# A change to a kernel

A Trainium2 kernel in raw Bass. Each change is traced through the code before it is run; then its result is given, and at the end why.

## The inputs

From the reference program:

~~~python
kernel_name = 'mk_recurrent_d1_jaxref_r4_9e49bf'
~~~

The reference program's inputs, by name, type and shape:

~~~text
L0_attn_hidden_states: float32 [4, 512, 512]
L0_attn_slope_rate: float32 [16, 1, 1]
L0_attn_w_qkv: float32 [6144, 512]
L0_attn_w_gate: float32 [2048, 512]
L0_attn_w_out: float32 [512, 2048]
L0_attn_norm_w: float32 [2048]
L0_ffn_router_weight: float32 [64, 512]
L0_ffn_router_bias: float32 [64]
L0_ffn_expert_bias: float32 [64, 512]
~~~

## The kernel

This version passes the check below.

~~~python
from contextlib import ExitStack
import numpy as np
import concourse.bass as bass
from concourse import mybir
ALU = mybir.AluOpType
ACT = mybir.ActivationFunctionType
F32 = mybir.dt.float32
F32R = mybir.dt.float32r
AX = mybir.AxisListType.X
P = 128
B, N, H = 4, 512, 512
NH, HD = 16, 128
KT = H // P
PAIRS = NH // 2
E = 64
TOP = 8
NX = 6
TAKEN = -3e38
WARM = 3
LN_EPS = 1e-5
RMS_EPS = 1e-6
QK0, VV, QK1, GG, OO = range(5)
QK = (QK0, QK1)
C = 2 * P
PART = 33
ROW = P + 8 * PART
class Lane:
    def __init__(self, sem):
        self.sem, self.count, self.queue, self.known = sem, 0, [], {}
    def wait_list(self, after):
        need = {}
        for ev in after:
            lane, v, _ = ev
            if self.known.get(lane, 0) >= v:
                continue
            if any(o is not ev and o[2].get(lane, 0) >= v and (o[0], o[1]) != (lane, v) for o in after):
                continue
            need[lane] = max(need.get(lane, 0), v)
        for lane, v, known in after:
            for k, kv in known.items():
                if self.known.get(k, 0) < kv:
                    self.known[k] = kv
            if self.known.get(lane, 0) < v:
                self.known[lane] = v
        return [(lane.sem, v) for lane, v in need.items()]
    def do(self, make, *after, mark=True):
        self.queue.append((self.wait_list([a for a in after if a]), make, (self.sem, 1) if mark else None))
        if not mark:
            return None
        self.count += 1
        known = dict(self.known)
        known[self] = self.count
        return (self, self.count, known)
    def dma(self, port, out, in_, *after):
        def make(eng):
            return eng.dma_start(out, in_)
        self.queue.append((self.wait_list([a for a in after if a]), make, (port.sem, 16)))
        port.count += 16
        known = dict(self.known)
        known[port] = port.count
        return (port, port.count, known)
    def play(self, eng):
        for waits, make, inc in self.queue:
            for sem, v in waits:
                eng.wait_ge(sem, v)
            ins = make(eng)
            if inc:
                ins.then_inc(*inc)
class Port:
    def __init__(self, sem):
        self.sem, self.count = sem, 0
class Ring:
    def __init__(self, n):
        self.free = [(i, ()) for i in range(n)]
    def take(self):
        return self.free.pop(0)
    def give(self, i, *evs):
        self.free.append((i, evs))
def build(nc, x, w, slope, norm_w, rw, rb, eb, ident_in, steps_in, out):
    gscr = nc.dram_tensor("gscr", (B * N, H), F32, kind="Internal").ap()
    dscr = nc.dram_tensor("dscr", (NH, ROW), F32, kind="Internal").ap()
    dtab = nc.dram_tensor("dtab", (NH, P, N), F32, kind="Internal").ap()
    with ExitStack() as ctx:
        def sb(name, shape, dt=F32):
            return ctx.enter_context(nc.sbuf_tensor(name, shape, dt))
        def sem(name):
            return ctx.enter_context(nc.semaphore(name))
        xh, xl = sb("xh", [P, 3, KT, N], F32R), sb("xl", [P, 3, KT, N], F32R)
        wh, wl = sb("wh", [P, 5, 1024], F32R), sb("wl", [P, 5, 1024], F32R)
        vh, vl = sb("vh", [P, 4, 256], F32R), sb("vl", [P, 4, 256], F32R)
        qh, ql = sb("qh", [P, N], F32R), sb("ql", [P, N], F32R)
        kh, kl = sb("kh", [P, 2, P], F32R), sb("kl", [P, 2, P], F32R)
        ph, pl = sb("ph", [P, 2, C], F32R), sb("pl", [P, 2, C], F32R)
        dh, dl = sb("dh", [P, 2, C], F32R), sb("dl", [P, 2, C], F32R)
        kvh, kvl = sb("kvh", [P, P], F32R), sb("kvl", [P, P], F32R)
        zh, zl = sb("zh", [P, 2, N], F32R), sb("zl", [P, 2, N], F32R)
        rhl = sb("rhl", [P, KT, 2 * E], F32R)
        eh, el = sb("eh", [P, H], F32R), sb("el", [P, H], F32R)
        whl, wT = sb("whl", [P, 2 * E], F32R), sb("wT", [P, P], F32R)
        qf, kf, vf = sb("qf", [P, N]), sb("kf", [P, N]), sb("vf", [P, 4, 512])
        pf, kt = sb("pf", [P, 2, P]), sb("kt", [P, 2, 2, P])
        raw = sb("raw", [P, 2, 1024])
        T = sb("T", [P, 4, N])
        D = sb("D", [P, 2, 2, N])
        sg = sb("sg", [P, 2, N])
        yacc = sb("yacc", [P, 2, 4, H])
        ss = sb("ss", [P, 2, N])
        sq = sb("sq", [P, 2, N])
        xs = sb("xs", [P, NX, H])
        lg = sb("lg", [P, 4, E])
        ex = sb("ex", [P, 4, E])
        en = sb("en", [P, 4, E])
        rest = sb("rest", [P, E])
        wt = sb("wt", [P, E])
        ident = sb("ident", [P, P])
        ebase = sb("ebase", [P, PART])
        mhalf = sb("mhalf", [P, 4])
        ones = sb("ones", [P, 1])
        dexp = sb("dexp", [P, PART])
        dval = sb("dval", [P, PART])
        dzero = sb("dzero", [NH, P])
        sl = sb("sl", [P, 1])
        nw = sb("nw", [P, NH])
        rbias = sb("rbias", [P, 1])
        st = sb("st", [P, 4, 6])
        mv = sb("mv", [P, 16, 2])
        ve = sb("ve", [P, 16])
        rstd = sb("rstd", [P, 16])
        mx = sb("mx", [P, 4])
        top = sb("top", [P, TOP])
        es = sb("es", [P, 4])
        s8 = sb("s8", [P, 1])
        ra = sb("ra", [P, 16, 2])
        vo = sb("vo", [P, 2, 4])
        ro = sb("ro", [P, 2, 4])
        psR = ctx.enter_context(nc.psum_tensor("psR", [P, 4, 512], F32))
        psS = ctx.enter_context(nc.psum_tensor("psS", [P, 1536], F32))
        psO = ctx.enter_context(nc.psum_tensor("psO", [P, 512], F32))
        pe, act, dve, pool = (Lane(sem(n)) for n in ("pe_done", "act_done", "dve_done", "pool_done"))
        sp = Lane(None)
        xs_port = [Port(sem(f"xs{i}")) for i in range(NX)]
        raw_port = [Port(sem(f"raw{i}")) for i in range(2)]
        d_port = [Port(sem(f"d{i}")) for i in range(2)]
        y_port = [[Port(sem(f"y{i}_{t}")) for t in range(4)] for i in range(2)]
        dscr_port = Port(sem("dscr_w"))
        def once(name, dst, src, *after):
            return sp.dma(Port(sem(name)), dst, src, *after)
        ring = Ring(4)
        tring = Ring(4)
        xring = Ring(NX)
        rring = Ring(2)
        sqring = Ring(2)
        def f32(ap):
            return ap.bitcast(F32)
        def mm(o, l, r, start, stop):
            return lambda e: e.matmul(o, l, r, start=start, stop=stop)
        def group(o, ops, after, then={}):
            for i, (l, r) in enumerate(ops):
                ev = pe.do(mm(o, l, r, i == 0, i == len(ops) - 1), *(after if i == 0 else ()), *then.get(i, ()),
                           mark=i == len(ops) - 1)
            return ev
        ln_ev = {}
        def load_x(tt):
            i, free = xring.take()
            return i, sp.dma(xs_port[i], xs[:, i, :], x[tt * P:(tt + 1) * P, :], *free)
        def moments(tt, i, ld):
            return dve.do(lambda v: v.bn_stats(st[:, tt % 4, :], xs[:, i, :]), ld)
        def spread(tt, e):
            e = dve.do(lambda v: v.bn_aggr(mv[:, tt, :], st[:, tt % 4, :]), e)
            e = dve.do(lambda v: v.tensor_scalar(ve[:, tt:tt + 1], mv[:, tt, 1:2], LN_EPS, None, ALU.add), e)
            ln_ev[tt] = pool.do(lambda g: g.tensor_tensor(rstd[:, tt:tt + 1], ve[:, tt:tt + 1], mhalf[:, 0:1],
                                                          ALU.pow), e, mhalf_ev)
        def stat(tt, i, ld):
            spread(tt, moments(tt, i, ld))
        def normalise(tt, i, ld):
            return dve.do(lambda v: v.tensor_scalar(xs[:, i, :], xs[:, i, :], mv[:, tt, 0:1], rstd[:, tt:tt + 1],
                                                    ALU.subtract, ALU.mult), ld, ln_ev[tt])
        x_ready, x_hi, x_used = {}, {}, {}
        def turn(i, nx, in_psO=False):
            bank, free = (None, o_free[0]) if in_psO else ring.take()
            dst = psO if in_psO else psR[:, bank, :]
            for k in range(KT):
                ev = pe.do(lambda e, k=k: e.transpose(dst[:, k * P:(k + 1) * P], xs[:, i, k * P:(k + 1) * P],
                                                      ident[:, :]), *((nx, ident_ev) + free if k == 0 else ()),
                           mark=k == KT - 1)
            xring.give(i, ev)
            return bank, ev
        def place(tt, bank, ev, slot, prev_use=None):
            t = tt % 4
            src = (psO[:, :] if bank is None else psR[:, bank, :]).rearrange("p (k t) -> p k t", k=KT)
            dh, dl = xh[:, slot, :, t * P:(t + 1) * P], xl[:, slot, :, t * P:(t + 1) * P]
            hi = act.do(lambda a: a.activation(dh, src, ACT.Copy), ev, prev_use)
            lo = dve.do(lambda v: v.tensor_sub(dl, src, f32(dh)), hi)
            if bank is None:
                o_free[0] = (lo,)
            else:
                ring.give(bank, lo)
            x_ready[slot] = x_ready[(slot, t)] = lo
            x_hi[(slot, t)] = hi
        def xpose(tt, i, nx, slot, prev_use=None):
            place(tt, *turn(i, nx), slot, prev_use)
        seq = list(range(PAIRS)) + list(range(PAIRS - 2, -1, -1))
        to_load = [(0, p) for p in (VV, QK0, GG, QK1, OO)]
        to_load += [(wi, p) for wi in range(1, len(seq)) for p in (VV, QK0, GG, QK1, OO)]
        w_ready, w_hi, w_used, loaded = {}, {}, {}, {}
        def load_piece():
            if to_load:
                wi, piece = to_load.pop(0)
                i, free = rring.take()
                loaded[(wi, piece)] = i, sp.dma(raw_port[i], raw[:, i, :], w[seq[wi], piece], *free)
        def split_half(wi, piece, c):
            i, ld = loaded[(wi, piece)]
            cs = slice(c * 512, c * 512 + 512)
            w_hi[(piece, c)] = hi = act.do(lambda e: e.activation(wh[:, piece, cs], raw[:, i, cs], ACT.Copy),
                                           ld, w_used.get(piece))
            w_ready[(piece, c)] = lo = dve.do(
                lambda e: e.tensor_sub(wl[:, piece, cs], raw[:, i, cs], f32(wh[:, piece, cs])), hi)
            if c == 1:
                rring.give(i, lo)
                load_piece()
        def split_piece(wi, piece):
            split_half(wi, piece, 0)
            split_half(wi, piece, 1)
        d_ready, d_used = {}, {}
        dtab_ev = {}
        def spread_decay(p0, p1):
            n = 2 * (p1 - p0)
            port = Port(sem(f"dtab{p0}"))
            for o, (off, step) in enumerate(((P, -1), (P + 1, 0))):
                src = bass.AP(tensor=dscr.tensor, offset=2 * p0 * ROW + off, ap=[[ROW, n], [step, P], [1, C]])
                ev = sp.dma(port, dtab[2 * p0:2 * p1, :, o * C:o * C + C], src, *dscr_ev)
            for p in range(p0, p1):
                dtab_ev[p] = ev
        def load_decay(wi):
            p = seq[wi]
            d_ready[wi] = sp.dma(d_port[wi % 2], D[:, wi % 2, :, :],
                                 dtab[2 * p:2 * p + 2].rearrange("h j t -> j h t"), *d_used.get(wi - 2, ()), dtab_ev[p])
        def project(slot, piece, off):
            bank, free = ring.take()
            ws = [slice(off + k * P, off + (k + 1) * P) for k in range(KT)]
            ops = [(wh[:, piece, ws[k]], xh[:, slot, k, :]) for k in range(KT)]
            ops += [(wh[:, piece, ws[k]], xl[:, slot, k, :]) for k in range(KT)]
            ops += [(wl[:, piece, ws[k]], xh[:, slot, k, :]) for k in range(KT)]
            ev = group(psR[:, bank, :], ops, (x_ready[slot], w_ready[(piece, off // 512)]) + free)
            w_used[piece] = x_used[slot] = ev
            return bank, ev
        owed = []
        def settle():
            while owed:
                owed.pop(0)()
        def silu(bank, ev, dst, src, hi_ap, lo_ap, done):
            t, free = tring.take()
            e = act.do(lambda a: a.activation(T[:, t, :], psR[:, bank, :], ACT.Sigmoid), ev, *free)
            e = dve.do(lambda v: v.tensor_mul(dst, psR[:, bank, :], T[:, t, :]), e)
            ring.give(bank, e)
            tring.give(t, e)
            if done == "q":
                ready["qf"] = e
            settle()
            def split():
                hi = act.do(lambda a: a.activation(hi_ap, src, ACT.Copy), e)
                ready[done] = dve.do(lambda v: v.tensor_sub(lo_ap, src, f32(hi_ap)), hi)
            owed.append(split)
        ready = {}
        def vslot(s, t):
            return s % 2 * 2 + (t >= 2)
        def values(s, t0, slot):
            bank, free = ring.take()
            for j in range(2):
                tk = slice((t0 + j) * P, (t0 + j + 1) * P)
                wv = [slice(k * 256, k * 256 + 256) for k in range(KT)]
                ops = [(xh[:, slot, k, tk], wh[:, VV, wv[k]]) for k in range(KT)]
                ops += [(xh[:, slot, k, tk], wl[:, VV, wv[k]]) for k in range(KT)]
                ops += [(xl[:, slot, k, tk], wh[:, VV, wv[k]]) for k in range(KT)]
                if s == 0 and t0 == j == 0:
                    then = {0: (x_hi[(slot, 0)], w_hi[(VV, 0)]), 2: (w_hi[(VV, 1)],),
                            4: (w_ready[(VV, 1)],), 8: (x_ready[(slot, 0)],)}
                else:
                    then = {0: (x_ready[(slot, t0 + j)], w_ready[(VV, 1)])}
                ev = group(psR[:, bank, j * 256:j * 256 + 256], ops, free if j == 0 else (), then)
            w_used[VV] = x_used[slot] = ev
            i = vslot(s, t0)
            silu(bank, ev, vf[:, i, :], vf[:, i, 0:256], vh[:, i, :], vl[:, i, :], ("v", s, t0 // 2))
        s_free, kt_free, kv_free = [()], [()], [()]
        def scores(u, done):
            for t in range(2):
                turned = pe.do(lambda e, t=t: e.transpose(psS[:, 1024 + t * P:1024 + t * P + P], kf[:, t * P:t * P + P],
                                                          ident[:, :]),
                               *((ready["k"], *kt_free[0]) if t == 0 else ()), mark=t == 1)
            for c in range(2):
                ts = slice(c * C + P, c * C + C)
                last = group(psS[:, 512 + c * P:512 + c * P + P], [(kf[:, ts], qf[:, ts])],
                             (ready["qf"], *s_free[0], *kv_free[0]) if c == 0 else ())
            if u > 0:
                last = state(u - 1, p_ready[u - 1])
            for c in range(2):
                qs = slice(c * C, c * C + C)
                ops = [(kh[:, c, :], qh[:, qs]), (kh[:, c, :], ql[:, qs]), (kl[:, c, :], qh[:, qs])]
                wide = group(psS[:, qs], ops, (done,) if c == 0 else ())
            return wide, last, turned
        def decayed(u, evs, wi, hh):
            wide, last, turned = evs
            tab, ready_d = D[:, wi % 2, hh, :], d_ready[wi]
            for k in range(2):
                end = C - 1 - k * P
                key = act.do(lambda a, k=k, end=end: a.activation(kt[:, u % 2, k, :],
                                                                  psS[:, 1024 + k * P:1024 + k * P + P],
                                                                  ACT.Copy, scale=tab[:, end:end + 1]), turned, ready_d)
            kt_free[0] = (key,)
            t, free = tring.take()
            src = psS[:, 0:512].rearrange("p (c t) -> p c t", c=2)
            dst = T[:, t, :].rearrange("p (c t) -> p c t", c=2)
            e = dve.do(lambda v: v.tensor_mul(dst, src, tab[:, 0:C].unsqueeze(1).to_broadcast([P, 2, C])),
                       wide, ready_d, *free)
            settle()
            hi = act.do(lambda a: a.activation(ph[:, :, :], dst, ACT.Copy), e)
            src_f = psS[:, 512:768].rearrange("p (c t) -> p c t", c=2)
            f = dve.do(lambda v: v.tensor_mul(pf[:, :, :], src_f, tab[:, 0:P].unsqueeze(1).to_broadcast([P, 2, P])),
                       last, *kv_free[0])
            s_free[0] = (f,)
            lo = dve.do(lambda v: v.tensor_sub(pl[:, :, :], dst, f32(ph[:, :, :])), hi)
            tring.give(t, lo)
            t2, free = tring.take()
            q = dve.do(lambda v: v.tensor_mul(T[:, t2, 0:C], qf[:, C:], tab[:, C:2 * C]), *free)
            d_used[wi] = key, q
            hi = act.do(lambda a: a.activation(dh[:, u % 2, :], T[:, t2, 0:C], ACT.Copy), q)
            q = dve.do(lambda v: v.tensor_sub(dl[:, u % 2, :], T[:, t2, 0:C], f32(dh[:, u % 2, :])), hi)
            tring.give(t2, q)
            return {"wide": lo, "last": f, "key": key, "query": q}
        def state(u, done):
            s, hh = divmod(u, 2)
            o = psS[:, 768:896]
            ops = [(kt[:, u % 2, k, :], vf[:, vslot(s, 0), k * 256 + hh * P:k * 256 + hh * P + P]) for k in range(2)]
            ev = group(o, ops, (done["key"], ready[("v", s, 0)]))
            hi = act.do(lambda a: a.activation(kvh[:, :], o, ACT.Copy), ev)
            done["state"] = lo = dve.do(lambda v: v.tensor_sub(kvl[:, :], o, f32(kvh[:, :])), hi)
            kv_free[0] = (lo,)
            return ev
        o_free, sg_free, ss_ev = [()], {}, {}
        def mix_chunks(s, hh, done):
            hs = slice(hh * P, hh * P + P)
            for c in range(2):
                i, qs = vslot(s, 2 * c), slice(c * C, c * C + C)
                ops = [(vh[:, i, hs], ph[:, c, :]), (vl[:, i, hs], ph[:, c, :]), (vh[:, i, hs], pl[:, c, :])]
                for j, (l, r) in enumerate(ops):
                    pe.do(mm(psO[:, qs], l, r, c == 0 and j == 0, False),
                          *((done["wide"], ready[("v", s, c)]) if j == 0 else ()),
                          *(o_free[0] if c == 0 and j == 0 else ()), mark=False)
            for c in range(2):
                i = vslot(s, 2 * c)
                ev = pe.do(mm(psO[:, c * C + P:c * C + C], vf[:, i, 256 + hh * P:256 + hh * P + P], pf[:, c, :],
                              False, False), done["last"], mark=c == 1)
            return ev
        def mix_state(u, done):
            d = u % 2
            ops = [(kvh[:, :], dh[:, d, :]), (kvl[:, :], dh[:, d, :]), (kvh[:, :], dl[:, d, :])]
            for j, (l, r) in enumerate(ops):
                ev = pe.do(mm(psO[:, C:], l, r, False, j == 2), *((done["state"], done["query"]) if j == 0 else ()),
                           mark=j == 2)
            return ev
        def gated(u, s, hh, head, ev, sig, first):
            t, free = tring.take()
            z = dve.do(lambda v: v.scalar_tensor_tensor(T[:, t, :], psO[:, :], nw[:, head:head + 1],
                                                        sg[:, u % 2, :], ALU.mult, ALU.mult),
                       ev, sig, nw_ev, *free)
            sg_free[u] = z
            def split():
                hi = act.do(lambda a: a.activation(zh[:, hh, :], T[:, t, :], ACT.Copy), z)
                ready["z"] = lo = dve.do(lambda v: v.tensor_sub(zl[:, hh, :], T[:, t, :], f32(zh[:, hh, :])), hi)
                tring.give(t, lo)
            settle()
            if u == 2 * S - 1:
                split()
            else:
                owed.append(split)
            j, qfree = sqring.take()
            q = act.do(lambda a: a.activation(sq[:, j, :], psO[:, :], ACT.Square), z, *qfree)
            o_free[0] = (z, q)
            y = s % 2
            if first:
                a = pool.do(lambda g: g.tensor_copy(ss[:, y, :], sq[:, j, :]), q, ss_ev.get(y))
            else:
                lane = dve if u == 2 * S - 1 else pool
                a = lane.do(lambda g: g.tensor_add(ss[:, y, :], ss[:, y, :], sq[:, j, :]), q, ss_ev.get(y))
            ss_ev[y] = a
            sqring.give(j, a)
        def gate(u, slot, hh):
            bank, ev = project(slot, GG, hh * 512)
            e = act.do(lambda a: a.activation(sg[:, u % 2, :], psR[:, bank, :], ACT.Sigmoid), ev, sg_free.get(u - 2))
            ring.give(bank, e)
            return e
        y_ev = {}
        def rms(y):
            for t in range(4):
                ev = pe.do(mm(psO[:, t:t + 1], ss[:, y, t * P:(t + 1) * P], ones[:, :], True, True),
                           *((ss_ev[y], ones_ev) + o_free[0] if t == 0 else ()), mark=t == 3)
            ss_ev[y] = ev
            e = dve.do(lambda v: v.tensor_scalar(vo[:, y, :], psO[:, 0:4], 1.0 / (NH * HD), RMS_EPS,
                                                 ALU.mult, ALU.add), ev)
            o_free[0] = (e,)
            rms_ev[y] = pool.do(lambda g: g.tensor_tensor(ro[:, y, :], vo[:, y, :], mhalf[:, :], ALU.pow),
                                e, mhalf_ev)
        rms_ev, held = {}, {}
        def out_tile(bank, t, heads, after):
            tk = slice(t * P, (t + 1) * P)
            for hh in heads:
                wo = slice(hh * 512, hh * 512 + 512)
                ops = [(zh[:, hh, tk], wh[:, OO, wo]), (zh[:, hh, tk], wl[:, OO, wo]), (zl[:, hh, tk], wh[:, OO, wo])]
                for j, (l, r) in enumerate(ops):
                    ev = pe.do(mm(psR[:, bank, :], l, r, hh == 0 and j == 0, hh == 1 and j == 2),
                               *(after if hh == heads[0] and j == 0 else ()), mark=j == 2)
            w_used[OO] = ev
            return ev
        def add_tile(y, t, bank, ev, first):
            acc = yacc[:, y, t, :]
            if first:
                e = dve.do(lambda v: v.tensor_copy(acc, psR[:, bank, :]), ev, y_ev.get((y, t)))
            else:
                e = dve.do(lambda v: v.tensor_add(acc, psR[:, bank, :], acc), ev, y_ev.get((y, t)))
            ring.give(bank, e)
            y_ev[(y, t)] = e
        def project_out(y, first):
            for t in range(4):
                bank, free = ring.take()
                ev = out_tile(bank, t, (0, 1), (ready["z"], w_ready[(OO, 1)]) + free)
                add_tile(y, t, bank, ev, first)
        def fetch(tt, where=xs):
            rows = slice(tt * P, (tt + 1) * P)
            if where is D:
                i, used = len(seq) % 2, d_used[len(seq) - 2]
                sp.dma(d_port[i], D[:, i, 0, :], x[rows, :], *used)
                ld = sp.dma(d_port[i], D[:, i, 1, :], gscr[rows, :], g_ev[tt], *used)
                held[tt] = D[:, i, 0, :], D[:, i, 1, :], (ld,), lambda e: None
            elif where is raw:
                i, free = rring.take()
                ld = sp.dma(raw_port[i], raw[:, i, 0:512], x[rows, :], *free)
                ld = sp.dma(raw_port[i], raw[:, i, 512:1024], gscr[rows, :], g_ev[tt], *free)
                held[tt] = raw[:, i, 0:512], raw[:, i, 512:1024], (ld,), lambda e: rring.give(i, e)
            else:
                i, ldx = load_x(tt)
                j, free = xring.take()
                ldg = sp.dma(xs_port[j], xs[:, j, :], gscr[rows, :], g_ev[tt], *free)
                def give(e):
                    xring.give(i, e)
                    xring.give(j, e)
                held[tt] = xs[:, i, :], xs[:, j, :], (ldx, ldg), give
        def finish_tile(y, tt, on_pool=False):
            t = tt % 4
            acc = yacc[:, y, t, :]
            xt, gt, landed, give = held.pop(tt)
            if on_pool:
                e = act.do(lambda a: a.activation(acc, acc, ACT.Copy, scale=ro[:, y, t:t + 1]), y_ev[(y, t)], rms_ev[y])
                e = pool.do(lambda g: g.tensor_mul(acc, acc, gt), e, *landed)
                e = pool.do(lambda g: g.tensor_add(acc, acc, xt), e)
            else:
                e = dve.do(lambda v: v.scalar_tensor_tensor(acc, acc, ro[:, y, t:t + 1], gt, ALU.mult, ALU.mult),
                           y_ev[(y, t)], rms_ev[y], *landed)
                e = dve.do(lambda v: v.tensor_add(acc, acc, xt), e)
            give(e)
            y_ev[(y, t)] = sp.dma(y_port[y][t], out[tt * P:(tt + 1) * P, :], acc, e)
        def scale_tile(y, tt, bank, ev, add):
            acc = yacc[:, y, tt % 4, :]
            xt, gt, landed, give = held[tt]
            if add:
                add_tile(y, tt % 4, bank, ev, False)
                y_ev[(y, tt % 4)] = dve.do(lambda v: v.tensor_mul(acc, acc, gt), y_ev[(y, tt % 4)], *landed)
                return
            e = dve.do(lambda v: v.tensor_mul(acc, psR[:, bank, :], gt), ev, *landed)
            ring.give(bank, e)
            y_ev[(y, tt % 4)] = e
        def finish_scaled_tile(y, tt, on_pool):
            t = tt % 4
            acc = yacc[:, y, t, :]
            xt, gt, landed, give = held.pop(tt)
            if on_pool:
                e = act.do(lambda a: a.activation(acc, acc, ACT.Copy, scale=ro[:, y, t:t + 1]), y_ev[(y, t)], rms_ev[y])
                e = pool.do(lambda g: g.tensor_add(acc, acc, xt), e)
            else:
                e = dve.do(lambda v: v.scalar_tensor_tensor(acc, acc, ro[:, y, t:t + 1], xt, ALU.mult, ALU.add),
                           y_ev[(y, t)], rms_ev[y])
            y_ev[(y, t)] = sp.dma(y_port[y][t], out[tt * P:(tt + 1) * P, :], acc, e)
        lg_ev, ex_ev, g_ev, rt = {}, {}, {}, {}
        def router_logits(b, slot):
            bank, free = ring.take()
            ops = [(rhl[:, k, :], xh[:, slot, k, :]) for k in range(KT)]
            ops += [(rhl[:, k, :], xl[:, slot, k, :]) for k in range(KT)]
            ev = group(psR[:, bank, :], ops, (x_ready[slot], r_ready) + free)
            x_used[slot] = ev
            t, tfree = xring.take()
            e = act.do(lambda a: a.activation(xs[:, t, :], psR[:, bank, :], ACT.Identity, bias=rbias[:, :]),
                       ev, rbias_ev, *tfree)
            ring.give(bank, e)
            rt["logits"] = t, e
        def router_shift(b):
            t, e = rt["logits"]
            bank2, free = ring.take()
            for k in range(4):
                ev = pe.do(lambda p, k=k: p.transpose(psR[:, bank2, k * P:(k + 1) * P], xs[:, t, k * P:(k + 1) * P],
                                                      ident[:, :]), *((e,) + free if k == 0 else ()), mark=k == 3)
            xring.give(t, ev)
            src = psR[:, bank2, :].rearrange("p (t e) -> p t e", t=4)
            e = act.do(lambda a: a.activation(en[:, :, :], src[:, :, E:2 * E], ACT.Copy), ev, rt.get("en_free"))
            e = dve.do(lambda v: v.tensor_add(lg[:, :, :], src[:, :, 0:E], en[:, :, :]), e, rt.get("top_done"))
            ring.give(bank2, e)
            e = dve.do(lambda v: v.tensor_reduce(mx[:, :], lg[:, :, :], AX, ALU.max), e, rt.get("mx"))
            for k in range(4):
                e2 = dve.do(lambda v, k=k: v.tensor_scalar(lg[:, k, :], lg[:, k, :], mx[:, k:k + 1], None,
                                                           ALU.subtract), e)
            rt["mx"] = e2
            lg_ev[b] = e2
        def router_exp(b):
            prev = rt.get("top_done")
            e1 = act.do(lambda a: a.activation(ex[:, :, :], lg[:, :, :], ACT.Sigmoid), lg_ev[b], prev)
            e2 = act.do(lambda a: a.activation(en[:, :, :], lg[:, :, :], ACT.Sigmoid, scale=-1.0), lg_ev[b], prev)
            e = dve.do(lambda v: v.reciprocal(en[:, :, :], en[:, :, :]), e2)
            ex_ev[b] = rt["en_free"] = e = dve.do(lambda v: v.tensor_mul(ex[:, :, :], ex[:, :, :], en[:, :, :]), e, e1)
            e = dve.do(lambda v: v.tensor_reduce(es[:, :], ex[:, :, :], AX, ALU.add), e, prev)
            rt["sums"] = dve.do(lambda v: v.reciprocal(ra[:, 4 * b:4 * b + 4, 1], es[:, :]), e)
        def router_top(tt):
            b, k = divmod(tt, 4)
            prev = rt.get("top_done")
            e = dve.do(lambda v: v.max(top[:, :], lg[:, k, :]), ex_ev[b], prev)
            e = dve.do(lambda v: v.match_replace(rest[:, :], top[:, :], lg[:, k, :], TAKEN), e)
            wv = dve.do(lambda v: v.scalar_tensor_tensor(wt[:, :], rest[:, :], TAKEN / 2, ex[:, k, :],
                                                         ALU.is_lt, ALU.mult), e)
            hi = act.do(lambda a: a.activation(whl[:, 0:E], wt[:, :], ACT.Copy), wv, rt.get("whl_free"))
            e = dve.do(lambda v: v.tensor_reduce(s8[:, :], wt[:, :], AX, ALU.add), wv)
            e = dve.do(lambda v: v.tensor_mul(ra[:, tt, 0:1], s8[:, :], ra[:, tt, 1:2]), e, rt["sums"])
            lo = dve.do(lambda v: v.tensor_sub(whl[:, E:2 * E], wt[:, :], f32(whl[:, 0:E])), hi)
            rt["top_done"] = rt["whl"] = lo
        def router_turn(tt):
            bank, free = ring.take()
            ev = pe.do(lambda p: p.transpose(psR[:, bank, 0:P], f32(whl[:, :]), ident[:, :]), rt["whl"], *free)
            rt["whl_free"] = ev
            e = act.do(lambda a: a.activation(wT[:, :], psR[:, bank, 0:P], ACT.Copy), ev, rt.get("wT_free"))
            ring.give(bank, e)
            rt["wT"] = e
        def router_out(tt, i, ld):
            bank, free = ring.take()
            ev = group(psR[:, bank, :], [(wT[:, :], eh[:, :]), (wT[:, :], el[:, :])], (rt["wT"], e_ready) + free)
            rt["wT_free"] = ev
            nx = normalise(tt, i, ld)
            t, tfree = tring.take()
            e = dve.do(lambda v: v.tensor_scalar(T[:, t, :], xs[:, i, :], ra[:, tt, 0:1], None, ALU.mult), nx, *tfree)
            e = dve.do(lambda v: v.scalar_tensor_tensor(T[:, t, :], psR[:, bank, :], ra[:, tt, 1:2], T[:, t, :],
                                                        ALU.mult, ALU.add), e, ev)
            ring.give(bank, e)
            sg_e = act.do(lambda a: a.activation(xs[:, i, :], T[:, t, :], ACT.Sigmoid), e)
            e = dve.do(lambda v: v.tensor_mul(xs[:, i, :], xs[:, i, :], T[:, t, :]), sg_e)
            tring.give(t, e)
            g_ev[tt] = sp.dma(xs_port[i], gscr[tt * P:(tt + 1) * P, :], xs[:, i, :], e)
            xring.give(i, g_ev[tt])
        mhalf_ev = pool.do(lambda g: g.memset(mhalf[:, :], -0.5))
        ebase_ev = pool.do(lambda g: g.memset(ebase[:, :], float(np.e)))
        ones_ev = pool.do(lambda g: g.memset(ones[:, :], 1.0))
        rzero_ev = pool.do(lambda g: g.memset(rbias[:, :], 0.0))
        z_ev = pool.do(lambda g: g.memset(dzero[:, :], 0.0))
        act.do(lambda a: a.activation(es[:, 0:1], ones[:, :], ACT.Sigmoid), ones_ev)
        first_x = [load_x(t) for t in range(4)]
        ident_ev = once("ident_in", ident[:, :], ident_in)
        load_piece()
        sl_ev = once("slope_in", sl[:, :], bass.AP(tensor=slope.tensor, offset=0, ap=[[1, NH], [0, 8], [1, 1]]))
        dexp_ev = once("steps_in", dexp[:, :], steps_in)
        load_piece()
        nw_ev = once("nw_in", nw[:, :], norm_w)
        rbias_ev = once("rb_in", rbias[0:E, :], rb, rzero_ev)
        second_x = [load_x(4 + t) for t in range(2)]
        idle, _ = tring.take()
        e = dve.do(lambda v: v.memset(T[:, idle, :], 0.0))
        for i in range(WARM):
            ev = pe.do(mm(psS[:, 0:512], T[:, idle, 0:P], T[:, idle, :], True, True), e)
        tring.give(idle, ev)
        m = [moments(t, *first_x[t]) for t in range(2)]
        normal, turned = [], []
        for t in range(4):
            spread(t, m[t])
            if t < 2:
                m.append(moments(t + 2, *first_x[t + 2]))
            if t > 0:
                normal.append(normalise(t - 1, *first_x[t - 1]))
                turned.append(turn(first_x[t - 1][0], normal[t - 1]))
        normal.append(normalise(3, *first_x[3]))
        turned.append(turn(first_x[3][0], normal[3], True))
        split_half(0, VV, 0)
        second_x += [load_x(6 + t) for t in range(2)]
        split_half(0, VV, 1)
        place(0, *turned[0], 0)
        place(1, *turned[1], 0)
        place(2, *turned[2], 0)
        place(3, *turned[3], 0)
        split_piece(0, QK0)
        e = pool.do(lambda g: g.tensor_scalar(dexp[:, :], dexp[:, :], sl[:, :], None, ALU.mult), sl_ev, dexp_ev)
        dval_ev = pool.do(lambda g: g.tensor_tensor(dval[:, :], ebase[:, :], dexp[:, :], ALU.pow), e, ebase_ev)
        dscr_ev = (
            sp.dma(dscr_port, bass.AP(tensor=dscr.tensor, offset=0, ap=[[ROW, NH], [1, P]]), dzero[:, :], z_ev),
            sp.dma(dscr_port, bass.AP(tensor=dscr.tensor, offset=P, ap=[[ROW, NH], [PART, 8], [1, PART]]), dval[:, :],
                   dval_ev),
        )
        spread_decay(0, 1)
        load_decay(0)
        for t in range(2):
            stat(4 + t, *second_x[t])
        split_piece(0, GG)
        order = [(p, b) for p in range(PAIRS) for b in (0, 1)]
        order += [(p, b) for p in range(PAIRS - 1, -1, -1) for b in (2, 3)]
        S = len(order)
        wi_of = [s // 2 if s < 16 else (s - 2) // 2 for s in range(S)]
        xslot = {0: 0, 1: 1, 2: 2, 3: 0}
        pend = {}
        def later(u, fn):
            pend.setdefault(u, []).append(fn)
        def prep_tile(tt, u, slot):
            later(u - 2.5, lambda: held.__setitem__(tt, load_x(tt)))
            later(u - 2, lambda: stat(tt, *held[tt]))
            later(u - 1, lambda: held.__setitem__(tt, (held[tt][0], normalise(tt, *held[tt]))))
            later(u, lambda: xpose(tt, *held[tt], slot, x_used.get(slot)))
        def router(b, u):
            slot = xslot[b]
            later(u, lambda: router_logits(b, slot))
            later(u + 1, lambda: router_shift(b))
            later(u + 2, lambda: router_exp(b))
            for t in range(4):
                tt, v = b * 4 + t, u + 3 + 2 * t
                later(v, lambda tt=tt: router_top(tt))
                later(v + 0.5, lambda tt=tt: held.__setitem__(tt, load_x(tt)))
                later(v + 1.2, lambda tt=tt: router_turn(tt))
                later(v + 1, lambda tt=tt: router_out(tt, *held[tt]))
        router(0, 4)
        router(1, 14)
        for t in range(4):
            prep_tile(8 + t, 19 + 2 * t, 2)
            prep_tile(12 + t, (30, 30, 31, 32)[t], 0)
        def finish(u, tt, after, where=xs):
            later(u + 0.5, lambda: fetch(tt, where))
            if after:
                later(after, lambda: finish_tile(tt // 4 % 2, tt))
        for t in range(4):
            finish(30 + t // 2, t, 31 + t // 2)
            finish(32 + t // 2, 4 + t, 33 + t // 2)
            finish(61, 8 + t, (63, 63, None, None)[t], raw if t == 3 else xs)
            finish((61, 61, 62.5, 62.5)[t], 12 + t, None, (raw, D, xs, xs)[t])
        router(2, 34)
        router(3, 44)
        def load_router():
            i, free = xring.take()
            held["r"] = i, sp.dma(xs_port[i], xs[:, i, 0:KT * E], rw, *free)
            j, free = xring.take()
            ld = sp.dma(xs_port[j], xs[0:E, j, :], eb, *free)
            held["e"] = j, sp.dma(xs_port[j], xs[E:P, j, :], eb, ld)
        def split_router():
            nonlocal r_ready, e_ready
            i, ld = held.pop("r")
            src = xs[:, i, 0:KT * E].rearrange("p (k e) -> p k e", k=KT)
            hi = act.do(lambda a: a.activation(rhl[:, :, 0:E], src, ACT.Copy), ld)
            r_ready = dve.do(lambda v: v.tensor_sub(rhl[:, :, E:2 * E], src, f32(rhl[:, :, 0:E])), hi)
            xring.give(i, r_ready)
            j, ld = held.pop("e")
            hi = act.do(lambda a: a.activation(eh[:, :], xs[:, j, :], ACT.Copy), ld)
            e_ready = dve.do(lambda v: v.tensor_sub(el[:, :], xs[:, j, :], f32(eh[:, :])), hi)
            xring.give(j, e_ready)
        r_ready = e_ready = None
        later(1.5, load_router)
        later(3, split_router)
        def hook(u):
            for fn in pend.pop(u, ()):
                fn()
        p_ready = {}
        sig = {}
        def finish_head(u):
            s, hh = divmod(u, 2)
            p, b = order[s]
            ev = mix_state(u, p_ready[u])
            gated(u, s, hh, 2 * p + hh, ev, sig[u], p == (0 if s < 16 else PAIRS - 1) and hh == 0)
        for s in range(S):
            p, b = order[s]
            slot, wi = xslot[b], wi_of[s]
            new_pair = s > 0 and wi_of[s - 1] != wi
            last_of_pair = s + 1 < S and wi_of[s + 1] != wi
            for hh in range(2):
                u = 2 * s + hh
                hook(u - 0.1)
                if u == 0:
                    values(0, 0, slot)
                    values(0, 2, slot)
                bank, ev = project(slot, QK[hh], 0)
                first_keys = kf.rearrange("p (c t) -> p c t", c=2)[:, :, 0:P]
                silu(bank, ev, kf[:, :], first_keys, kh[:, :, :], kl[:, :, :], "k")
                if u == 0:
                    stat(6, *second_x[2])
                bank, ev = project(slot, QK[hh], 512)
                silu(bank, ev, qf[:, :], qf[:, :], qh[:, :], ql[:, :], "q")
                if u == 1:
                    sig[u] = gate(u, slot, hh)
                    for t in range(2):
                        xpose(4 + t, second_x[t][0], normal[t], 1)
                if u == 1:
                    for t in range(2, 4):
                        xpose(4 + t, second_x[t][0], normal[t], 1)
                if hh == 1 and s > 0:
                    first, last = (0, PAIRS - 1) if s - 1 < 16 else (PAIRS - 1, 0)
                    project_out((s - 1) % 2, order[s - 1][0] == first)
                    if order[s - 1][0] == last:
                        rms((s - 1) % 2)
                if new_pair and hh == 0:
                    split_piece(wi, GG)
                if last_of_pair and hh == 1:
                    split_piece(wi + 1, QK0)
                hook(u + 0.2)
                if s == 0 and hh == 0:
                    settle()
                    sig[u] = gate(u, slot, hh)
                    stat(7, *second_x[3])
                    split_piece(0, QK1)
                elif hh == 0:
                    values(s, 2, slot)
                elif s + 1 < S:
                    values(s + 1, 0, xslot[order[s + 1][1]])
                if u > 0:
                    mix_chunks(*divmod(u - 1, 2), p_ready[u - 1])
                if u == 2 * S - 1:
                    settle()
                evs = scores(u, ready["q"])
                if u == 0:
                    normal = [normalise(4 + t, *second_x[t]) for t in range(4)]
                p_ready[u] = decayed(u, evs, wi, hh)
                if 1 < u < 2 * S - 1:
                    sig[u] = gate(u, slot, hh)
                if new_pair:
                    split_piece(wi, (QK1, OO)[hh])
                if u > 0:
                    finish_head(u - 1)
                    if hh == 0:
                        settle()
                if u == 2 * S - 1:
                    sig[u] = gate(u, slot, hh)
                if s == 0 and hh == 1:
                    split_piece(0, OO)
                if s == 0 and hh == 0:
                    spread_decay(1, PAIRS)
                if s == 0 and hh == 0 or new_pair and hh == 1:
                    if wi + 1 < len(seq):
                        load_decay(wi + 1)
                if last_of_pair and hh == 0:
                    split_piece(wi + 1, VV)
                hook(u)
                hook(u + 0.5)
        y, b = (S - 1) % 2, order[S - 1][1]
        settle()
        tiles = [ring.take() for t in range(4)]
        for t, (bank, free) in enumerate(tiles):
            out_tile(bank, t, (0,), (ready["z"], w_ready[(OO, 1)]) + free)
            if t == 1:
                state(2 * S - 1, p_ready[2 * S - 1])
                finish_tile((S - 2) % 2, order[S - 2][1] * 4 + 2)
                finish_tile((S - 2) % 2, order[S - 2][1] * 4 + 3, True)
        mix_chunks(S - 1, 1, p_ready[2 * S - 1])
        finish_head(2 * S - 1)
        for t, (bank, _) in enumerate(tiles):
            if t > 0:
                pe.do(mm(psR[:, bank, :], ident[:, :], yacc[:, y, t, :], False, False), y_ev[(y, t)], mark=False)
        for t, (bank, _) in enumerate(tiles):
            ev = out_tile(bank, t, (1,), (ready["z"],))
            scale_tile(y, b * 4 + t, bank, ev, t == 0)
            if t == 0:
                rms(y)
        for t in (1, 0, 2, 3):
            finish_scaled_tile(y, b * 4 + t, t == 0)
        assert not pend
        ends = [y_ev[(y, t)] for y in range(2) for t in range(4)]
        with nc.Block() as block:
            @block.tensor
            def _(e):
                pe.play(e)
            @block.scalar
            def _(e):
                act.play(e)
            @block.vector
            def _(e):
                dve.play(e)
            @block.gpsimd
            def _(e):
                pool.play(e)
            @block.sync
            def _(e):
                sp.play(e)
                for port in xs_port + [dscr_port]:
                    e.wait_ge(port.sem, port.count)
                for lane, v, _ in ends:
                    e.wait_ge(lane.sem, v)
def kernel(L0_attn_hidden_states, L0_attn_slope_rate, L0_attn_w_qkv, L0_attn_w_gate, L0_attn_w_out, L0_attn_norm_w,
           L0_ffn_router_weight, L0_ffn_router_bias, L0_ffn_expert_bias):
    import concourse.bacc as _bacc
    from concourse.bass_utils import run_bass_kernel_spmd as _run
    def as_np(a):
        return np.ascontiguousarray(np.asarray(a))
    wq = as_np(L0_attn_w_qkv).reshape(PAIRS, 2, 3, HD, KT, P)
    wg = as_np(L0_attn_w_gate).reshape(PAIRS, 2, HD, KT, P)
    wo = as_np(L0_attn_w_out).reshape(H, PAIRS, 2, HD)
    w = np.empty((PAIRS, 5, P, 1024), wq.dtype)
    for i, piece in enumerate(QK):
        w[:, piece, :, 0:512] = wq[:, i, 1].transpose(0, 3, 2, 1).reshape(PAIRS, P, 512)
        w[:, piece, :, 512:1024] = wq[:, i, 0].transpose(0, 3, 2, 1).reshape(PAIRS, P, 512)
    w[:, VV] = wq[:, :, 2].transpose(0, 4, 3, 1, 2).reshape(PAIRS, P, 1024)
    w[:, GG] = wg.transpose(0, 4, 1, 3, 2).reshape(PAIRS, P, 1024)
    w[:, OO] = wo.transpose(1, 3, 2, 0).reshape(PAIRS, P, 1024)
    arrays = {
        "x": as_np(L0_attn_hidden_states).reshape(B * N, H),
        "w": w,
        "slope": as_np(L0_attn_slope_rate).reshape(NH, 1),
        "norm_w": np.ascontiguousarray(as_np(L0_attn_norm_w).reshape(NH, HD).T),
        "rw": np.ascontiguousarray(as_np(L0_ffn_router_weight).reshape(E, KT, P).transpose(2, 1, 0)).reshape(P, KT * E),
        "rb": as_np(L0_ffn_router_bias).reshape(E, 1),
        "eb": as_np(L0_ffn_expert_bias),
        "ident_in": np.eye(P, dtype=np.float32),
        "steps_in": -np.tile(np.arange(8 * PART, dtype=np.float32).reshape(8, PART), (NH, 1)),
    }
    nc = _bacc.Bacc("TRN2", target_bir_lowering=False, num_devices=1, dynamic_dma_scratch_size=4096)
    args = {n: nc.dram_tensor(n, a.shape, mybir.dt.from_np(a.dtype), kind="ExternalInput").ap()
            for n, a in arrays.items()}
    out = nc.dram_tensor("out_0_dram", (B * N, H), F32, kind="ExternalOutput").ap()
    build(nc, **args, out=out)
    r = _run(nc, [arrays], core_ids=[0])
    return r.results[0]["out_0_dram"].reshape(B, N, H)
~~~

## The check

Each version is built for the chip and then run in the instruction-level simulator with its race detector on. The run must end, and the outputs must be finite and agree with the reference within bounds. A version can fail by a data race, a semaphore race, a deadlock, NaN or inf, wrong values, a read of memory that it has not written, or a refusal by the build. The simulator fills memory that was never written with NaN and refuses most reads of bytes that still belong to an earlier tile. The race detector takes semaphore waits and drains, with what follows from them, as order. Queue order serves between TensorE's matmuls and transposes, except in the row-tile case below; on another engine it does not order a compute instruction's write after an earlier compute instruction's read, whatever the distance. It also counts as data races, when nothing orders them, two engines on one PSUM bank and 32-partition quadrant, reads included; two matmuls from different row tiles of one tiling mode into one bank and quadrant; and two Pool instructions in which different Q7 cores both read or both write the same 16 partitions, the cores being counted from each operand's start partition. A wait on an engine's compute instruction covers its earlier compute instructions. Most reads of SBUF or PSUM bytes last written under another tensor's name are refused, padding included.

## Change 1, to the kernel above

~~~diff
--- before.py
+++ after.py
@@ -722,11 +722,13 @@
                 evs = scores(u, ready["q"])
                 if u == 0:
                     normal = [normalise(4 + t, *second_x[t]) for t in range(4)]
+                if new_pair and hh == 0:
+                    split_piece(wi, QK1)
                 p_ready[u] = decayed(u, evs, wi, hh)
                 if 1 < u < 2 * S - 1:
                     sig[u] = gate(u, slot, hh)
-                if new_pair:
-                    split_piece(wi, (QK1, OO)[hh])
+                if new_pair and hh == 1:
+                    split_piece(wi, OO)
                 if u > 0:
                     finish_head(u - 1)
                     if hh == 0:
@@ -746,15 +748,15 @@
                 hook(u + 0.5)
         y, b = (S - 1) % 2, order[S - 1][1]
         settle()
+        state(2 * S - 1, p_ready[2 * S - 1])
+        mix_chunks(S - 1, 1, p_ready[2 * S - 1])
         tiles = [ring.take() for t in range(4)]
         for t, (bank, free) in enumerate(tiles):
             out_tile(bank, t, (0,), (ready["z"], w_ready[(OO, 1)]) + free)
             if t == 1:
-                state(2 * S - 1, p_ready[2 * S - 1])
+                finish_head(2 * S - 1)
                 finish_tile((S - 2) % 2, order[S - 2][1] * 4 + 2)
                 finish_tile((S - 2) % 2, order[S - 2][1] * 4 + 3, True)
-        mix_chunks(S - 1, 1, p_ready[2 * S - 1])
-        finish_head(2 * S - 1)
         for t, (bank, _) in enumerate(tiles):
             if t > 0:
                 pe.do(mm(psR[:, bank, :], ident[:, :], yacc[:, y, t, :], False, False), y_ev[(y, t)], mark=False)
~~~

### Trace

1. The diff, in order.
   - Hunk 1a: for `new_pair and hh == 0`, `split_piece(wi, QK1)` moves from after `gate` to before `decayed`. It touches `wh`/`wl[:, QK1]`, a `raw` slot, `rring`, and the ScalarE, VectorE and SP queues.
   - Hunk 1b: the later call keeps only the `hh == 1` case, `split_piece(wi, OO)`.
   - Hunk 2a: `state(63, ...)` (S = 32) and `mix_chunks(31, 1, ...)` move ahead of `ring.take()` and the head-0 `out_tile` calls. They touch `psS[:, 768:896]`, `kvh`, `kvl` and `psO`.
   - Hunk 2b: `finish_head(63)` moves to t == 1, before the two `finish_tile` calls. It touches `psO`, `zh`/`zl[:, 1]`, `sq`, `ss` and `ready["z"]`.

2. Hunk 1: does the raw order break? `to_load` runs VV, QK0, GG, QK1, OO. The splits are still called as VV and QK0 of the next pair, then GG, QK1, OO, so `rring` is given back in load order. For wi = 1 (s = 2, u = 4), QK1's hi waits on `loaded[(1, QK1)]` and `w_used.get(QK1)`. That last use is a projection at u = 3, already queued on TensorE. Nothing in `decayed` or `gate` reads piece QK1. The middle pairs repeat this, and no wait points forward, so no cycle forms.

3. Hunk 2b: does `finish_head(63)` at t == 1 disturb the remaining head-0 tiles? `gated` runs its split at once because `u == 2 * S - 1`, so `ready["z"]` becomes the head-1 lo. Tiles 2 and 3 then wait on a later VectorE event, whose TensorE producer `mix_state(63)` is already ahead in the queue. `zh[:, 0]` is not rewritten. The `ss` add waits for `q`, which waits for `z`, all queued earlier. No cycle.

4. Hunk 2a, psO: `mix_chunks(31, 1)` waits on `done["wide"]`, `ready[("v", 31, c)]` and `o_free[0]`, the (z, q) pair of u = 62. Both readers of `psO` are covered.

5. Hunk 2a, psS: `psS` is 1536 fp32 after the four psR banks. Columns 0–511 are its first bank, 512–1023 its second, 1024–1535 its third. `state(63)` writes columns 768–895, in the second bank. Who else uses that bank late? In `decayed(63)`, `f = dve.do(lambda v: v.tensor_mul(pf[:, :, :], src_f, ...), last, ...)` has VectorE read columns 512–767 of the same bank, on all partitions.

6. Does anything make `state(63)` wait for f(63)? Its group waits on `(done["key"], ready[("v", s, 0)])`.
   - `key` is a ScalarE event queued before `e` and `f`; it waits on `turned` and `ready_d`.
   - `("v", 31, 0)` comes from `values(31, 0)` at u = 61, long before f(63).
   - The event that carries f is `done["last"]`, or `s_free[0]`. `state` names neither. At ordinary u, `scores(u)` waits on `*s_free[0]` before calling `state(u - 1)`, but no `scores(64)` exists.

7. Could an earlier TensorE wait cover it? After `scores(63)` the TensorE queue holds:
   - `mix_state(62)`, which waits on `done["state"]` and `done["query"]` of 62. The lo of `state(62)` is put on VectorE inside `scores(63)`, before `decayed(63)`, so it precedes f(63).
   - `gate(63)`, whose `project` waits on `x_ready`, the GG `w_ready` and the bank's free event. The four psR banks were last returned by `project_out` of s = 30, whose `add_tile` events precede `scores(63)`.
   - Hooks 63 and 63.5, which queue tile finishing and fetches only, with no TensorE work.
   - The `settle()` after the loop, which queues only ScalarE and VectorE work.
   
   So TensorE reaches `state(63)` without having seen f(63).

8. What ordered it before? `state(63)` followed `out_tile(bank, 0, (0,), ...)`, which waits on `ready["z"]`, the lo of z(62). That lo sits on VectorE after f(63), so it covered the read. The move removes that wait. `mix_chunks(31, 1)` does wait on `done["wide"]` and `done["last"]`, but it stands after `state(63)` in the queue.

9. Is disjointness of columns enough? The Trainium skill's PSUM page says a TensorE write and a VectorE read on one bank and quadrant collide even at disjoint columns, and asks for a semaphore guard by bank × quadrant. The guard is missing here. The other readers of that bank, kvh and kvl of `state(62)`, are covered by the wait in `mix_state(62)`.

10. Weighing: hunk 1 and the move of `finish_head` close. The moved `state(63)` leaves its write to psS's second bank unordered with f(63)'s read. That lack of order holds on every schedule, and comes before any effect on values. A PSUM bank conflict reported as a data race is expected first.

Verdict before the run: it fails with a data race (chance of passing: 4 in 100).

### Result

The version failed with a data race.

~~~text
PsumBankConflict: PSUM bank conflict (core 0): PE WRITE(psS) and the earlier DVE READ(psS) both use PSUM bank 5, partitions 0-31, and nothing orders them: the earlier instruction is DVE instruction #1464 and engine PE is only synchronized with DVE instructions through #1462.
Prior Instruction I-11629 : DVE TensorTensor wait:S[dve_done]>=1462 out=[dt.float32@pf_set:[[256, 128], [1, 256]]] in=[dt.float32@psS_set+512:[[1536, 128], [1, 256]], dt.float32@D_set+512:[[2048, 128], [0, 2], [1, 128]]] op=AluOpType.mult  update:S[dve_done]++1
Current Instruction I-6672 :  PE Matmult wait:S[act_done]>=1121 out=[dt.float32@psS_set+768:[[1536, 128], [1, 128]]] in=[dt.float32@vf_set+1152:[[2048, 128], [1, 128]], dt.float32@kt_set+256:[[512, 128], [1, 128]]] start_tensor_calc=True stop_tensor_calc=False tile_size=(128, 128) tile_position=(0, 0) 
~~~

## Trying a fix

Steps 5 to 8 found this: DVE #1464 is f(63), reading psS+512; the PE Matmult at psS+768 waits only for act_done>=1121, with DVE known through #1462, both in bank 5. `state` can itself wait for `done["last"]`, wherever it is called.

~~~diff
--- before.py
+++ after.py
@@ -332,5 +332,5 @@
             o = psS[:, 768:896]
             ops = [(kt[:, u % 2, k, :], vf[:, vslot(s, 0), k * 256 + hh * P:k * 256 + hh * P + P]) for k in range(2)]
-            ev = group(o, ops, (done["key"], ready[("v", s, 0)]))
+            ev = group(o, ops, (done["key"], ready[("v", s, 0)], done["last"]))
             hi = act.do(lambda a: a.activation(kvh[:, :], o, ACT.Copy), ev)
             done["state"] = lo = dve.do(lambda v: v.tensor_sub(kvl[:, :], o, f32(kvh[:, :])), hi)
~~~

The first matmul of `state(63)` now waits for f(63), so its write and the later kvh and kvl reads follow that read of the bank. f(63) waits only for `state(62)`, queued earlier, so no cycle forms. Earlier calls already saw f through `s_free[0]`, so their waits should stay the same. The remaining risk is a second fault in the moved `finish_head(63)` or QK1 split; their orders appear closed. Chance of passing: 92 in 100.

The patched version passed the check.

The run confirms that `done["last"]` supplies the missing order; it passed in the simulator and was not run on a chip. The patch cures the fault and keeps both hunks, giving up the overlap of `state(63)` with f(63). It does not prove either hunk alone.

## Why change 1 failed

The deciding rule is that no two engines may use one PSUM bank and quadrant unordered, disjoint columns included. It stands in the check, the message and the Trainium skill's PSUM page. In the passing kernel the wait of `out_tile` on `ready["z"]`, queued ahead of `state(63)`, protected the read. By that page an overlap on a chip raises `PSUM_COLLISION` and returns wrong data to the reader; not run.

The trace in hindsight. Steps 6 to 9 decided it, and the message confirms the pair, the bank and the missing wait. One slip, in step 7: "Hooks 63 and 63.5, which queue tile finishing and fetches". Hook 63.5 queues nothing: the late fetches are keyed 61.5 and 63, and the two late `finish_tile` calls 63. The conclusion, no TensorE work there, stands. The closings for hunk 1 and the moved `finish_head` were not settled by the failing run; the patched version keeps both moves and passes, which supports them together in the simulator.

To carry over. When a matmul group is moved ahead of other TensorE work, list which reads and writes by other engines of its PSUM bank, in the quadrants it touches and disjoint columns included, were ordered only by the waits of the instructions it now precedes.
